# A change to a kernel

A Trainium2 kernel in Tile for eight cores. Each change is traced through the code before it is run; then its result is given, and at the end why.

## The inputs

From the reference program:

~~~python
kernel_name = 'mk_seq_preln_d1_jaxref_r8_f33dcc'
~~~

The reference program's inputs, by name, type and shape, before any split over the cores:

~~~text
L0_attn_X: bfloat16 [1, 2048, 256]
L0_attn_ln_g: bfloat16 [256]
L0_attn_ln_b: bfloat16 [256]
L0_attn_Wq: bfloat16 [256, 256]
L0_attn_bq: bfloat16 [256]
L0_attn_Wk: bfloat16 [256, 256]
L0_attn_bk: bfloat16 [256]
L0_attn_Wv: bfloat16 [256, 256]
L0_attn_bv: bfloat16 [256]
L0_attn_Wo: bfloat16 [256, 256]
L0_attn_bo: bfloat16 [256]
L0_ffn_SU_ug: bfloat16 [256]
L0_ffn_SU_dp: bfloat16 [1024]
L0_ffn_Wscale_ug: bfloat16 [2048]
L0_ffn_Wscale_dp: bfloat16 [256]
L0_ffn_W_up: bfloat16 [1024, 256]
L0_ffn_W_gate: bfloat16 [1024, 256]
L0_ffn_W_down: bfloat16 [256, 1024]
~~~

## The kernel

This version passes the check below.

~~~python
import itertools
import numpy as np
import ml_dtypes
import concourse.bass as bass
from concourse import mybir
dt = mybir.dt
AF = mybir.ActivationFunctionType
ALU = mybir.AluOpType
AX = mybir.AxisListType
BF, F32, I32 = dt.bfloat16, dt.float32, dt.int32
G = [list(range(8))]
NEG = -1.0e9
EPS = 1e-5
MARGIN = 280.0
KEYS = 64
PACE = 40
LMAX = 1e30
def _had(n):
    h = np.array([[1.0]], np.float32)
    while h.shape[0] < n:
        h = np.block([[h, h], [h, -h]])
    return h
def _blk(a):
    return a.reshape(2, 128, 256).transpose(1, 0, 2).reshape(128, 512)
_CW = {}
NC0 = 128 * 3 + 2
def _consts():
    p = np.arange(128)
    tri = np.where(p[:, None] > p[None, :], NEG, 0.0)
    hm = np.zeros((128, 2), np.float32)
    for h in range(2):
        for o in (0, 64):
            hm[o + 16 * h:o + 16 * h + 16, h] = 1.0
            hm[o + 32 + h, h] = 1.0
    half = np.concatenate([np.eye(128)[:, 64 * (r % 2):64 * (r % 2) + 64] for r in range(8)], 1)
    parts = [
        ("ident", np.eye(128)),
        ("tri", tri),
        ("maskq", np.concatenate([tri.T[:, 0:64]] * 2, 1)),
        ("hm", hm),
        ("maskf", tri.T),
        ("H", _blk(_had(256) / 16.0)),
        ("Hp", _had(128)),
        ("Hn", -_had(128)),
        ("half", half),
    ]
    off = 0
    for n, a in parts:
        _CW[n] = (off, off + a.shape[1])
        off += a.shape[1]
    return np.concatenate([a for _, a in parts], 1).astype(np.float32).astype(ml_dtypes.bfloat16)
def input_shard_spec():
    ax = ("core_a", "core_b", "hbm")
    return {
        "L0_attn_Wq": (None, ax),
        "L0_attn_Wk": (None, ax),
        "L0_attn_Wv": (None, ax),
        "L0_attn_bq": (ax,),
        "L0_attn_bk": (ax,),
        "L0_attn_bv": (ax,),
        "L0_ffn_W_up": (ax, None),
        "L0_ffn_W_gate": (ax, None),
        "L0_ffn_W_down": (ax, None),
        "L0_ffn_Wscale_dp": (ax,),
    }
def kernel(tc, ins, outs):
    nc = tc.nc
    V, A, T, P, SY = nc.vector, nc.scalar, nc.tensor, nc.gpsimd, nc.sync
    I = {k.split("_", 1)[1]: v for k, v in ins.items()}
    out = outs[0]
    cdram = nc.inline_tensor(_consts(), name="consts")
    ncw = cdram.shape[1] - 512
    eng = mybir.EngineType
    with (
        tc.tile_pool(name="sb", bufs=1) as sb,
        tc.tile_pool(name="wk", bufs=2) as wk,
        tc.tile_pool(name="pp", bufs=5) as pp,
        tc.tile_pool(name="psS", bufs=2, space=bass.MemoryType.PSUM) as psS,
        tc.tile_pool(name="psA", bufs=1, space=bass.MemoryType.PSUM) as psA,
        tc.tile_pool(name="psM", bufs=3, space=bass.MemoryType.PSUM) as psM,
    ):
        def m(shape, d, name):
            return psM.tile(shape, d, name=name, tag="m")
        def cc(n, a=None, b=None):
            o, e = _CW[n]
            return cst[:, o + (a or 0): (e if b is None else o + b)]
        def gather(*pairs):
            with tc.collective(replica_groups=G, shared_outs=[d for d, _ in pairs], sems=len(pairs)) as cl:
                incs = [cl.remote_dma_broadcast_einops(d, a, remote_sem=r, repeat="R p f -> S p R f")
                        for r, (d, a) in zip(cl.sems, pairs)]
                for r, inc, (d, _) in zip(cl.sems, incs, pairs):
                    cl.wait_inc(r, inc, acquire=[d])
        xs = sb.tile([128, 2, 256], BF, name="xs")
        xr = I["attn_X"][0].rearrange("(c r j) d -> r c j d", c=4, r=8)
        cst = sb.tile([128, ncw], BF, name="cst")
        gb = sb.tile([128, 2, 2], BF, name="gb")
        wraw = sb.tile([128, 3, 2, 32], BF, name="wraw")
        braw = sb.tile([1, 3, 32], BF, name="braw")
        with tc.manual_schedule(engines={eng.SP, eng.Activation}):
            pid = SY.partition_id()
            for t in range(2):
                SY.dma_start(xs[:, t, :], xr[bass.ds(pid, 1), 2 * t:2 * t + 2].rearrange("r c j d -> (r c) j d"))
            A.dma_start(cst[:, 0:NC0], cdram[:, 0:NC0])
            A.dma_start(gb[:, 0, :], I["attn_ln_g"].rearrange("(k p) -> p k", p=128))
            A.dma_start(gb[:, 1, :], I["attn_ln_b"].rearrange("(k p) -> p k", p=128))
            for i, n in ((1, "k"), (0, "q")):
                A.dma_start(wraw[:, i], I[f"attn_W{n}"].rearrange("(k p) c -> p k c", p=128))
            wsu = sb.tile([128, 2, 1], BF, name="wsu")
            wn = sb.tile([128, 2, 256], BF, name="wn")
            wsd = sb.tile([32, 1], BF, name="wsd")
            wd = sb.tile([32, 1024], BF, name="wd")
            su = sb.tile([128, 2], BF, name="su")
            sd = sb.tile([128, 8], BF, name="sd")
            x4 = sb.tile([64, 2, 256], BF, name="x4")
            bob = sb.tile([128, 256], BF, name="bob")
            wo = sb.tile([128, 2, 256], BF, name="wo")
            wqk = sb.tile([128, 2, 128], BF, name="wqk")
            brow = sb.tile([1, 128], BF, name="brow")
            hs = sb.tile([128, 64], BF, name="hs")
            SY.dma_start(wsu[:], I["ffn_Wscale_ug"].rearrange("(g r p) -> p g r", g=2, r=8)[:, :, bass.ds(pid, 1)])
            SY.dma_start(wn[:, 0, :], I["ffn_W_up"][:, :])
            SY.dma_start(wn[:, 1, :], I["ffn_W_gate"][:, :])
            SY.dma_start(wsd[:], I["ffn_Wscale_dp"].rearrange("(p o) -> p o", o=1))
            SY.dma_start(wd[:], I["ffn_W_down"][:, :])
            for i, n in ((1, "k"), (0, "q"), (2, "v")):
                SY.dma_start(braw[:, i, :], I[f"attn_b{n}"].rearrange("(o c) -> o c", o=1))
            SY.dma_start(cst[:, NC0:ncw], cdram[:, NC0:ncw])
            SY.dma_start(wraw[:, 2], I["attn_Wv"].rearrange("(k p) c -> p k c", p=128))
            SY.dma_start(su[:], I["ffn_SU_ug"].rearrange("(k p) -> p k", p=128))
            SY.dma_start(sd[:], I["ffn_SU_dp"].rearrange("(k p) -> p k", p=128))
            SY.dma_start(bob[:], I["attn_bo"].rearrange("(o d) -> o d", o=1).to_broadcast([128, 256]))
            SY.dma_start(x4[:].unsqueeze(1), xr[bass.ds(pid, 1), 2:4].rearrange("r c j d -> j r c d"))
            SY.dma_start(hs[:].unsqueeze(1), cdram[:, ncw:ncw + 512].rearrange("p (r n) -> p r n", r=8)[:, bass.ds(pid, 1), :])
            SY.dma_start(wo[:], I["attn_Wo"].rearrange("(k p) d -> p k d", p=128))
        warm = sb.tile([128, 512], BF, name="warm")
        onesr = sb.tile([1, 128], BF, name="onesr")
        onec = sb.tile([128, 1], BF, name="onec")
        gbf = sb.tile([128, 2, 2], F32, name="gbf")
        bcol = sb.tile([128, 3], F32, name="bcol")
        hmf = sb.tile([128, 2], F32, name="hmf")
        bvb = sb.tile([128, 32], F32, name="bvb")
        nb = sb.tile([128, 2, 256], BF, name="nb")
        xnT = sb.tile([128, 2, 2, 2, 64], BF, name="xnT")
        xa = [sb.tile([128, 8, 2, 64], BF, name=f"xa{c}") for c in range(2)]
        xa23 = sb.tile([128, 8, 2, 2, 64], BF, name="xa23")
        mhalf = sb.tile([128, 1], F32, name="mhalf")
        qT = [sb.tile([128, 512], BF, name=f"qT{c}") for c in range(4)]
        kT = [sb.tile([128, 2, 512], BF, name=f"kT{c}") for c in range(4)]
        va = [sb.tile([128, 4, 2, 32], BF, name=f"va{c}") for c in range(4)]
        cm = [sb.tile([128, 4, 128], BF, name=f"cm{c}") for c in range(4)]
        kz = sb.tile([128, 2, KEYS], BF, name="kz")
        xb01 = sb.tile([128, 256], F32, name="xb01")
        xb = sb.tile([64, 2, 256], F32, name="xb")
        flg = sb.tile([128, 4, 8], F32, name="flg")
        ans = [sb.tile([128, 8, 32], BF, name=f"an{c}") for c in range(4)]
        rcv = [sb.tile([128, 8, 32], BF, name=f"rcv{c}") for c in range(4)]
        fl = sb.tile([128, 2], BF, name="fl")
        flall = sb.tile([128, 8, 2], BF, name="flall")
        wall = sb.tile([128, 8, 768], BF, name="wall")
        oall = {c: sb.tile([128 if c == 0 else 64, 8, 256], BF, name=f"oall{c}") for c in (0, 2)}
        oal = sb.tile([64, 8, 2, 128], BF, name="oal")
        def tok(c, k):
            return xa[c][:, :, k, :] if c < 2 else xa23[:, :, c - 2, k, :]
        def clear(c):
            P.memset(va[c][:], 0.0)
            P.memset(va[c][:, :, :, 16:17], 1.0)
            P.memset(cm[c][:], 0.0)
        mvs = [sb.tile([128, 2], F32, name=f"mv{t}") for t in range(2)]
        rss = [sb.tile([128, 1], F32, name=f"rs{t}") for t in range(2)]
        def stats(t):
            st = wk.tile([128, 6], F32, name="st")
            V.bn_stats(st[:], xs[:, t, :])
            V.bn_aggr(mvs[t][:], st[:])
            ve = wk.tile([128, 1], F32, name="ve")
            V.tensor_scalar(ve[:], mvs[t][:, 1:2], 1.0 + EPS, EPS * EPS, ALU.mult, ALU.add)
            P.tensor_tensor(rss[t][:], ve[:], mhalf[:], ALU.pow)
        def normed(t):
            V.tensor_scalar(nb[:, t, :], xs[:, t, :], mvs[t][:, 0:1], rss[t][:], ALU.subtract, ALU.mult)
            if t == 0:
                V.tensor_copy(gbf[:], gb[:])
            else:
                biases()
            pt = m([128, 2, 2, 64], BF, "pt")
            for k in range(2):
                T.transpose(pt[:, k].rearrange("p c n -> p (c n)"), nb[:, t, 128 * k:128 * k + 128], cc("ident"))
            return pt
        def own(t, pt):
            for k in range(2):
                V.tensor_scalar(xnT[:, t, :, k, :], pt[:, k], gbf[:, 0, k:k + 1], gbf[:, 1, k:k + 1], ALU.mult, ALU.add)
            if t == 0:
                with tc.collective(replica_groups=G, shared_outs=[xa[0][:], xa[1][:]], sems=2) as cl:
                    for c in range(2):
                        inc = cl.remote_dma_broadcast_einops(
                            xa[c][:].rearrange("p R k n -> p R (k n)"), xnT[:, 0, c].rearrange("p k n -> p (k n)"),
                            remote_sem=cl.sems[c], repeat="R p f -> S p R f")
                    for c in range(2):
                        cl.wait_inc(cl.sems[c], inc, acquire=[xa[c][:]])
            else:
                gather((xa23[:].rearrange("p R c k n -> p R (c k n)"), xnT[:, 1].rearrange("p c k n -> p (c k n)")))
        def biases():
            pb_ = m([128, 33], F32, "pbias")
            T.matmul(pb_[:, 0:1], lhsT=brow[:], rhs=onesr[:, 0:1], start=True, stop=True)
            T.matmul(pb_[:, 1:33], lhsT=onesr[:], rhs=braw[:, 2, :], start=True, stop=True)
            V.tensor_copy(bcol[:, 0:1], pb_[:, 0:1])
            V.tensor_scalar(bcol[:, 1:3], hmf[:], pb_[:, 0:1], None, ALU.mult)
            V.tensor_copy(bvb[:], pb_[:, 1:33])
        def proj(c):
            p = m([128, 512], F32, "pj")
            for k in range(2):
                T.matmul(p[:], lhsT=wqk[:, k, :], rhs=tok(c, k), start=k == 0, stop=k == 1)
            return p
        def evac_k(c, p):
            masked(kT[c][0:64], p[64:128], 512)
        def masked(dst, src, n):
            V.scalar_tensor_tensor(dst, src.unsqueeze(1).to_broadcast([64, 2, n]), bcol[64:128, 0:1],
                                   hmf[64:128].unsqueeze(2).to_broadcast([64, 2, n]), ALU.add, ALU.mult)
        def evac_q(c, p):
            V.tensor_scalar(qT[c][:], p[:], bcol[:, 0:1], None, ALU.add)
        def proj_max(c):
            mx = wk.tile([128, 4, 2], F32, name="mx")
            pm = m([128, 4, 2, KEYS], F32, "pm")
            for j in range(4):
                T.matmul(pm[:, j], lhsT=qT[c][:, 128 * j:128 * j + 128], rhs=kz[:], start=True, stop=True)
            V.tensor_reduce(mx[:], pm[:], axis=AX.X, op=ALU.max)
            set_shift(c, mx)
        def set_shift(c, mx):
            V.tensor_scalar(cm[c][:, :, 32:34], mx[:], -1.0, -MARGIN, ALU.mult, ALU.add)
        def first_chunk(pt1):
            half = [slice(0, 256), slice(256, 512)]
            p = [m([128, 256], F32, f"p0{e}") for e in range(2)]
            for e in range(2):
                for k in range(2):
                    T.matmul(p[e][:], lhsT=wqk[:, k, :], rhs=xa[0][:, 4 * e:4 * e + 4, k, :], start=k == 0, stop=k == 1)
            masked(kz[0:64], p[0][64:128, 0:KEYS], KEYS)
            V.tensor_scalar(qT[0][:, half[0]], p[0][:], bcol[:, 0:1], None, ALU.add)
            A.activation(qT[0][:, half[1]], p[1][:], AF.Identity, bias=bcol[:, 0:1])
            own(1, pt1)
            clear(1)
            ph1 = prep_hup()
            A.copy(suf[:], su[:])
            for h in range(2):
                evac_k0(p, 0, h)
            pm = [psS.tile([128, 256], F32, name=f"pm0{e}", tag="S") for e in range(2)]
            mx = [wk.tile([128, 2, 2], F32, name=f"mx0{e}") for e in range(2)]
            for j in range(4):
                o = pm[j // 2][:, 128 * (j % 2):128 * (j % 2) + 128]
                T.matmul(o, lhsT=qT[0][:, 128 * j:128 * j + 128], rhs=kz[:].rearrange("p h n -> p (h n)"), start=True, stop=j > 0)
                if j == 0:
                    T.matmul(o, lhsT=cc("ident"), rhs=cc("maskq"), start=False, stop=True)
            p1 = proj(1)
            for e in range(2):
                V.tensor_reduce(mx[e][:], pm[e][:].rearrange("p (j h n) -> p j h n", j=2, h=2), axis=AX.X, op=ALU.max)
                V.tensor_scalar(cm[0][:, 2 * e:2 * e + 2, 32:34], mx[e][:], -1.0, -MARGIN, ALU.mult, ALU.add)
            evac_k0(p, 1, 0)
            A.activation(qT[1][:], p1[:], AF.Identity, bias=bcol[:, 0:1])
            evac_k0(p, 1, 1)
            for e in range(2):
                ps = psS.tile([128, 256], F32, name=f"ps0{e}", tag="S")
                for j in range(2):
                    T.matmul(ps[:, 128 * j:128 * j + 128], lhsT=cm[0][:, 2 * e + j, :], rhs=cc("ident"), start=True, stop=True)
                V.tensor_copy(qT[0][32:64, half[e]], ps[32:64])
            return p1, ph1
        def evac_k0(p, e, h):
            A.activation(kT[0][0:64, h, 256 * e:256 * e + 256], p[e][64:128], AF.Identity,
                         bias=bcol[64:128, 1 + h:2 + h], scale=hmf[64:128, h:h + 1])
        def proj_shift(c):
            ps = m([128, 4, 128], F32, "ps")
            for j in range(4):
                T.matmul(ps[:, j, :], lhsT=cm[c][:, j, :], rhs=cc("ident"), start=True, stop=True)
            pf = ps[32:64].rearrange("p j n -> p (j n)")
            V.tensor_copy(qT[c][32:64], pf)
            shifted.add(c)
        def project(c):
            for k in range(2):
                yield 262, 0
                if k == 0:
                    p = m([128, 512], F32, "pj")
                T.matmul(p[:], lhsT=wqk[:, k, :], rhs=tok(c, k), start=k == 0, stop=k == 1)
            evac_q(c, p)
            yield from values(c)
            yield 270, 1
            proj_max(c)
            yield 270, 2
            proj_shift(c)
            yield 0, 1
            evac_k(c, p)
            keyed.add(c)
        def values(c):
            for j in range(4):
                if j % 2 == 0:
                    yield 210, 0
                if j == 0:
                    pv = m([128, 4, 32], F32, "pv")
                for e in range(2):
                    po = pv[64 * e:64 * e + 64, j, :]
                    for k in range(2):
                        T.matmul(po, lhsT=tok(c, k)[:, 2 * j + e, :],
                                 rhs=wraw[:, 2, k, :], start=k == 0, stop=k == 1)
            V.tensor_tensor(va[c][:, :, :, 0:16], pv[:].rearrange("p j (h r) -> p j h r", h=2),
                            bvb[:].rearrange("p (h r) -> p h r", h=2).unsqueeze(1).to_broadcast([128, 4, 2, 16]), ALU.add)
        accs, Ss, prs, done = {}, {}, {}, {}
        shifted, keyed = {0}, {0, 1}
        def span(c, kb):
            return max(0, 128 * (kb - 4 * c))
        def parts(c, kb):
            if kb == 4 * c + 2:
                return [(kb, 256, 256), (kb + 1, 384, 128)]
            return [(kb, span(c, kb), span(c, kb))]
        def first(c, kb):
            return min(p[2] for p in parts(c, kb))
        def scores(c, kb):
            assert c in shifted
            S = Ss[c, kb] = psS.tile([128, 2, 512], F32, name="S", tag="S")
            for b, q0, o in parts(c, kb):
                kc, kj = b // 4, b % 4
                assert kc in keyed
                if c == 0 and kb == 0:
                    for e in (0, 256):
                        for h in range(2):
                            T.matmul(S[:, h, e:e + 256], lhsT=kT[0][:, h, 0:128], rhs=qT[0][:, e:e + 256], start=True, stop=True)
                    continue
                for h in range(2):
                    T.matmul(S[:, h, o:o + 512 - q0], lhsT=kT[kc][:, h, 128 * kj:128 * kj + 128], rhs=qT[c][:, q0:512],
                             start=True, stop=kb != 14)
                    if kb == 14:
                        T.matmul(S[:, h, o:o + 128], lhsT=cc("ident"), rhs=cc("tri"), start=False, stop=True)
        def exps(c, kb):
            o = first(c, kb)
            pr = prs[c, kb] = pp.tile([128, 2, 512], BF, name="pr")
            A.activation(pr[:, :, o:512], Ss.pop((c, kb))[:, :, o:512], AF.Exp, scale=0.25)
            if 4 * c <= kb < 14:
                n = len(parts(c, kb))
                v = pr[:, :, o:o + 128 * n].rearrange("p h (b i) -> p h b i", b=n)
                P.affine_select(out=v, in_=v, pattern=[[0, 2], [0, n], [1, 128]],
                                compare_op=ALU.is_ge, fill=zero, base=0, channel_multiplier=-1)
        def av(c, kb):
            if kb == 0:
                accs[c] = psA.tile([128, 4, 2, 17], F32, name="acc", tag="acc")
                T.matmul(accs[c][:].rearrange("p j h r -> p (j h r)"), lhsT=warm[:, 0:128], rhs=warm[:, 0:136], start=True, stop=True)
            pr = prs.pop((c, kb))
            for b, q0, o in parts(c, kb):
                for j in range(q0 // 128, 4):
                    for h in range(2):
                        T.matmul(accs[c][:, j, h, :], lhsT=pr[:, h, o - q0 + 128 * j:o - q0 + 128 * j + 128], rhs=va[b // 4][:, b % 4, h, 0:17],
                                 start=False, stop=True, skip_group_check=True)
            done[c] = done.get(c, 0) + 1
            if done[c] == 4 * c + 3:
                rl = wk.tile([128, 4, 2], F32, name="rl")
                V.reciprocal(rl[:], accs[c][:, :, :, 16])
                for e in range(2):
                    V.tensor_tensor(ans[c][:].rearrange("p (j e) (h r) -> p j e h r", e=2, h=2)[:, :, e], accs[c][:, :, :, 0:16],
                                    rl[:].unsqueeze(3).to_broadcast([128, 4, 2, 16]), ALU.mult)
                V.tensor_scalar(flg[:, c].rearrange("p (s h) -> p s h", h=2), accs[c][:, :, :, 16], LMAX, None, ALU.is_le)
                send(c)
        def send(c):
            with tc.collective(replica_groups=G, shared_outs=[rcv[c][:]], sems=1) as cl:
                (r,) = cl.sems
                inc = cl.remote_dma_broadcast_einops(rcv[c][:], ans[c][:], remote_sem=r, rearrange="R p S f -> S p R f")
                cl.wait_inc(r, inc, acquire=[rcv[c][:]])
        def own_flags():
            V.tensor_reduce(fl[:, 0:1], flg[:].rearrange("p c s -> p (c s)"), axis=AX.X, op=ALU.min)
            V.tensor_copy(fl[:, 1:2], fl[:, 0:1])
        wsuf = sb.tile([128, 2, 1], F32, name="wsuf")
        suf = sb.tile([128, 2], F32, name="suf")
        wdf = sb.tile([32, 1], F32, name="wdf")
        wsc = sb.tile([128, 2, 256], BF, name="wsc")
        wds = sb.tile([32, 1024], BF, name="wds")
        wT = sb.tile([128, 2, 256], BF, name="wT")
        wdt = sb.tile([128, 8, 32], BF, name="wdt")
        mine = sb.tile([128, 768], BF, name="mine")
        def prep_scale():
            A.copy(wsuf[:], wsu[:])
            for g in range(2):
                A.activation(wsc[:, g, :], wn[:, g, :], AF.Copy, scale=wsuf[:, g, :])
            A.mul(wdf[:], wsd[:], 1.0 / 32)
            A.activation(wds[:], wd[:], AF.Copy, scale=wdf[:])
        def prep_up():
            pw = m([128, 2, 2, 128], BF, "pw")
            for k in range(2):
                for g in range(2):
                    T.transpose(pw[:, k, g, :], wsc[:, g, 128 * k:128 * k + 128], cc("ident"))
            V.tensor_copy(wT[:], pw[:].rearrange("p k g n -> p k (g n)"))
        def prep_down():
            pd = m([128, 8, 32], BF, "pd")
            for j in range(8):
                T.transpose(pd[:, j, :], wds[:, 128 * j:128 * j + 128], cc("ident")[0:32, 0:32])
            V.tensor_copy(wdt[:], pd[:])
        def prep_hup():
            ph1 = psA.tile([128, 2, 256], F32, name="ph1", tag="acc")
            for k in range(2):
                for j in range(2):
                    T.matmul(ph1[:, k, :], lhsT=cc("H", 256 * j + 128 * k, 256 * j + 128 * k + 128), rhs=wT[:, j, :],
                             start=j == 0, stop=j == 1)
            return ph1
        def evac_hup(ph1):
            for k in range(2):
                V.tensor_scalar(mine[:, 256 * k:256 * k + 256], ph1[:, k, :], suf[:, k:k + 1], None, ALU.mult)
        def hdown():
            for lo in range(0, 8, 2):
                yield 300, 0
                if lo == 0:
                    ph = m([128, 8, 32], F32, "ph")
                prep_hdown(ph, lo, lo + 2)
        def prep_hdown(ph, lo, hi):
            h8 = _had(8)
            for i in range(lo, hi):
                for j in range(8):
                    T.matmul(ph[:, i, :], lhsT=cc("Hp" if h8[i, j] > 0 else "Hn"), rhs=wdt[:, j, :],
                             start=j == 0, stop=j == 7)
            if hi == 8:
                V.tensor_tensor(mine[:, 512:768].rearrange("p (i o) -> p i o", i=8), ph[:],
                                sd[:].unsqueeze(2).to_broadcast([128, 8, 32]), ALU.mult)
        def gate_up(dst, c0, lo, hi, u):
            for i in range(lo, hi):
                for k in range(2):
                    T.matmul(dst[:, i - lo, :], lhsT=wall[:, i, 256 * k + c0:256 * k + c0 + 128], rhs=u[:, k, :],
                             start=k == 0, stop=k == 1)
        def down(po, zs, lo, hi):
            for i in range(lo, hi):
                T.matmul(po[:], lhsT=zs[:, i - lo, :], rhs=wall[:, :, 512 + 32 * i:544 + 32 * i], start=i == 0, stop=i == 7)
        DOWN, OUT, SEND = (261, 1), (0, 2), (0, 3)
        def tail(cs, last, with_flags=False):
            nt, c = 64 * len(cs), cs[0]
            hot = heat if last else (lambda n: None)
            res = xb01[:] if c == 0 else xb[:, c - 2, :]
            yield 70 * len(cs), 0
            if last:
                px = m([nt, 256], F32, "px")
                for i, r in enumerate((x4[:, c - 2, :], bob[0:nt, :])):
                    T.matmul(px[:], lhsT=cc("ident")[0:nt, 0:nt], rhs=r, start=i == 0, stop=False)
            pa = m([128, 2, nt], F32, "pa")
            for k in range(2):
                for e, ce in enumerate(cs):
                    T.matmul(pa[:, k, 64 * e:64 * e + 64], lhsT=rcv[ce][:, 4 * k:4 * k + 4, :].rearrange("p r f -> p (r f)"),
                             rhs=hs[:], start=True, stop=True)
            aT = wk.tile([128, 2, nt], BF, name="aT")
            V.tensor_copy(aT[:], pa[:])
            yield 262, 2 - int(last)
            if not last:
                px = m([nt, 256], F32, "px")
            for k in range(2):
                T.matmul(px[:], lhsT=aT[:, k, :], rhs=wo[:, k, :], start=k == 0 and not last, stop=k == 1)
            x2 = wk.tile([nt, 256], F32, name="x2")
            st = wk.tile([nt, 6], F32, name="st2")
            if last:
                V.bn_stats(st[:], px[:])
            else:
                V.tensor_tensor(x2[:], px[:], res, ALU.add)
                V.bn_stats(st[:], x2[:])
            mv = wk.tile([nt, 2], F32, name="mv2")
            V.bn_aggr(mv[:], st[:])
            rs = wk.tile([nt, 1], F32, name="rs2")
            ve = wk.tile([nt, 1], F32, name="ve2")
            V.tensor_scalar(ve[:], mv[:, 1:2], EPS, None, ALU.add)
            yield 0, 2
            P.tensor_tensor(rs[:], ve[:], mhalf[0:nt, :], ALU.pow)
            yield 0, 1
            n = wk.tile([nt, 256], BF, name="n")
            if last:
                V.tensor_scalar(n[:], px[:], mv[:, 0:1], None, ALU.subtract)
                dg = wk.tile([nt, nt], BF, name="dg")
                V.tensor_scalar(dg[:], cc("ident")[0:nt, 0:nt], rs[:], None, ALU.mult)
            else:
                V.tensor_scalar(n[:], x2[:], mv[:, 0:1], rs[:], ALU.subtract, ALU.mult)
            yield 70 * len(cs), 1
            hot(3)
            pn = m([128, 2, nt], F32 if last else BF, "pn")
            for k in range(2):
                if last:
                    T.matmul(pn[:, k, :], lhsT=n[:, 128 * k:128 * k + 128], rhs=dg[:], start=True, stop=True)
                else:
                    T.transpose(pn[:, k, :], n[:, 128 * k:128 * k + 128], cc("ident")[0:nt, 0:nt])
            u = wk.tile([128, 2, nt], BF, name="u")
            V.tensor_copy(u[:], pn[:])
            if last:
                V.tensor_copy(x2[:], px[:])
                pgs = [psS.tile([128, 4, 64], F32, name=f"pgl{f}", tag="S") for f in range(2)]
                pus = [m([128, 4, 64], F32, f"pul{f}") for f in range(2)]
                sil = [wk.tile([128, 4, 64], BF, name=f"sil{f}") for f in range(2)]
                z = [wk.tile([128, 4, 64], BF, name=f"zl{f}") for f in range(2)]
                yield 0, 0
                for f in range(2):
                    gate_up(pgs[f], 128, 4 * f, 4 * f + 4, u)
                    A.activation(sil[f][:], pgs[f][:], AF.Silu)
                for f in range(2):
                    gate_up(pus[f], 0, 4 * f, 4 * f + 4, u)
                yield 0, 0
                for f in range(2):
                    V.tensor_tensor(z[f][:], sil[f][:], pus[f][:], ALU.mult)
                osl = [wk.tile([64, 128], BF, name=f"osl{f}") for f in range(2)]
                pol = [psS.tile([64, 128], F32, name=f"pol{f}", tag="S") for f in range(2)]
                for f in range(2):
                    for i in range(8):
                        T.matmul(pol[f][:], lhsT=z[i // 4][:, i % 4, :], rhs=wall[:, 4 * f:4 * f + 4, 512 + 32 * i:544 + 32 * i],
                                 start=i == 0, stop=i == 7)
                    V.tensor_tensor(osl[f][:], pol[f][:], x2[:, 128 * f:128 * f + 128], ALU.add)
                with tc.collective(replica_groups=G, shared_outs=[oal[:]], sems=2) as cl:
                    for f in range(2):
                        inc = cl.remote_dma_broadcast_einops(oal[:, :, f, :], osl[f][:], remote_sem=cl.sems[f], repeat="R p f -> S p R f")
                    for f in range(2):
                        cl.wait_inc(cl.sems[f], inc, acquire=[oal[:, :, f, :]])
                return
            z = wk.tile([128, 8, nt], BF, name="z")
            R = len(cs)
            w = 8 // R
            for r in range(R):
                i0 = w * r
                yield 270, 1 - r
                pg = m([128, w, nt], F32, "pg")
                gate_up(pg[:, 0:w // 2], 128, i0, i0 + w // 2, u)
                yield 270, 0
                gate_up(pg[:, w // 2:w], 128, i0 + w // 2, i0 + w, u)
                yield 270, 1
                th = wk.tile([128, w, nt], F32, name="th")
                A.activation(th[:], pg[:], AF.Tanh, scale=0.5)
                pup = m([128, w, nt], F32, "pup")
                gate_up(pup[:, 0:w // 2], 0, i0, i0 + w // 2, u)
                yield 270, 0
                z1 = wk.tile([128, w, nt], F32, name="z1")
                V.scalar_tensor_tensor(z1[:], th[:], 1.0, pg[:], ALU.add, ALU.mult)
                gate_up(pup[:, w // 2:w], 0, i0 + w // 2, i0 + w, u)
                yield 0, 1
                V.scalar_tensor_tensor(z[:, i0:i0 + w, :], z1[:], 0.5, pup[:], ALU.mult, ALU.mult)
            for i in range(0, 8, 2):
                yield DOWN if i == 0 else (262, 0)
                if i == 0:
                    po = m([nt, 256], F32, "po")
                down(po, z[:, i:i + 2], i, i + 2)
            yield OUT
            os_ = wk.tile([nt, 256], BF, name="os")
            V.tensor_tensor(os_[:], po[:], x2[:], ALU.add)
            yield SEND
            if c == 3:
                gather((oal[:].rearrange("p r f d -> p r (f d)"), os_[:]))
                return
            gather((oall[c][:], os_[:]), *([(flall[:], fl[:])] if with_flags else []))
            for e, ce in enumerate(cs):
                SY.dma_start(out[0, 512 * ce:512 * ce + 512].rearrange("(r j) d -> j r d", r=8), oall[c][64 * e:64 * e + 64])
        def fallback():
            for c in range(4):
                evac_q(c, proj(c))
                part = wk.tile([128, 4, 2, 4], F32, name="part")
                V.memset(part[:], NEG)
                for j in range(4):
                    for b in range(c + 1):
                        w = 512 if b < c else 128 * (j + 1)
                        for h in range(2):
                            pm = m([128, 512], F32, "pmf")
                            T.matmul(pm[:, 0:w], lhsT=qT[c][:, 128 * j:128 * j + 128], rhs=kT[b][:, h, 0:w],
                                     start=True, stop=b < c)
                            if b == c:
                                T.matmul(pm[:, w - 128:w], lhsT=cc("ident"), rhs=cc("maskf"), start=False, stop=True)
                            V.tensor_reduce(part[:, j, h, b:b + 1], pm[:, 0:w], axis=AX.X, op=ALU.max)
                mx = wk.tile([128, 4, 2], F32, name="mx")
                V.tensor_reduce(mx[:], part[:], axis=AX.X, op=ALU.max)
                set_shift(c, mx)
                proj_shift(c)
            for c in range(4):
                done[c] = 0
                for kb in range(4 * c + 3):
                    scores(c, kb)
                    exps(c, kb)
                    av(c, kb)
                if c:
                    run(tail([0, 1] if c == 1 else [c], False))
        def run(*gs):
            for _ in itertools.chain(*gs):
                pass
        def heat(n):
            w = psA.tile([128, 512], F32, name="heat", tag="acc")
            for _ in range(n):
                T.matmul(w[:], lhsT=warm[:, 0:128], rhs=warm[:], start=True, stop=True)
        zero = P.to_reg(0.0)
        with tc.manual_schedule(engines={eng.PE, eng.Activation, eng.DVE, eng.Pool}):
            V.memset(warm[:], 0.0)
            V.memset(wqk[:], 0.0)
            V.memset(brow[:], 0.0)
            V.memset(brow[:, 96:98], 1.0)
            V.memset(kz[:], 0.0)
            for c in range(2):
                V.memset(kT[c][64:128], 0.0)
            P.memset(mhalf[:], -0.5)
            P.memset(onesr[:], 1.0)
            P.memset(onec[:], 1.0)
            clear(0)
            for c in range(2, 4):
                P.memset(kT[c][64:128], 0.0)
            heat(12)
            stats(0)
            for i in (1, 0):
                A.copy(wqk[:, :, 64 * i:64 * i + 32], wraw[:, i])
            prep_scale()
            own(0, normed(0))
            heat(2)
            V.tensor_copy(hmf[:], cc("hm"))
            stats(1)
            prep_up()
            heat(4)
            for i in (1, 0):
                V.tensor_copy(brow[:, 64 * i:64 * i + 32], braw[:, i, :])
            pt1 = normed(1)
            p1, ph1 = first_chunk(pt1)
            proj_max(1)
            scores(0, 0)
            evac_hup(ph1)
            run(values(0))
            clear(2)
            clear(3)
            P.tensor_tensor(xb01[:], xs[:, 0, :], bob[:], ALU.add)
            P.tensor_tensor(xb[:], x4[:], bob[0:64].unsqueeze(1).to_broadcast([64, 2, 256]), ALU.add)
            steps = [(c, kb) for c in range(4) for kb in range(4 * c + 3)]
            def unit(f, cost, *a):
                yield cost, 0
                f(*a)
            chains = [
                [0, 0, unit(proj_shift, 270, 1)],
                [0, 0, unit(evac_k, 0, 1, p1)],
                [1, 5, project(2)],
                [4, 6, values(1)],
                [5, 9, unit(prep_down, 300)],
                [7, 13, hdown()],
                [13, 13, unit(gather, 0, (wall[:], mine[:]))],
                [11, 16, project(3)],
                [25, 40, tail([2], False)],
                [14, 40, tail([0, 1], False, True)],
            ]
            nxt = {id(g): next(g[2]) for g in chains}
            late, lag = [], (3, 2)
            room = 0
            for n, (c, kb) in enumerate(steps):
                if n + 1 < len(steps):
                    scores(*steps[n + 1])
                exps(c, kb)
                room = min(room, 100) + 1.66 * (512 - first(c, kb)) + 52 + PACE
                if n + 1 < len(steps):
                    room -= sum(1.03 * (512 - q0) for _, q0, _ in parts(*steps[n + 1]))
                for q in [q for q in late if n - q >= (lag[steps[q][1]] if steps[q][1] < 2 else 1 + (steps[q][1] >= 4 * steps[q][0]))]:
                    av(*steps[q])
                    room -= sum(0.36 * (512 - q0) for _, q0, _ in parts(*steps[q]))
                    late.remove(q)
                late.append(n)
                for g in chains:
                    while nxt[id(g)] is not None and n >= g[0]:
                        cost, gap = nxt[id(g)]
                        if gap:
                            g[0] = max(g[0], n + gap) if g[0] <= n else g[0]
                            nxt[id(g)] = (cost, 0)
                            continue
                        if cost and room < cost / 2 and n < g[1]:
                            break
                        room -= cost
                        nxt[id(g)] = next(g[2], None)
            for q in late:
                av(*steps[q])
            own_flags()
            def finish(g, *stop):
                while nxt[id(g)] is not None and nxt[id(g)] not in stop:
                    nxt[id(g)] = next(g[2], None)
            for g in chains[:-2] + chains[-1:]:
                finish(g, SEND)
            finish(chains[-2], DOWN, OUT, SEND)
            t3 = tail([3], True)
            next(t3)
            next(t3)
            run(chains[-1][2])
            next(t3)
            finish(chains[-2], OUT, SEND)
            next(t3)
            next(t3)
            finish(chains[-2])
            f1 = wk.tile([128, 1], BF, name="f1")
            V.tensor_reduce(f1[:], flall[:, :, 0], axis=AX.X, op=ALU.min)
            next(t3)
            pfl = psA.tile([1, 1], F32, name="pfl", tag="acc")
            T.matmul(pfl[:], lhsT=f1[:], rhs=onec[:], start=True, stop=True)
            fi = wk.tile([1, 1], I32, name="fi")
            V.tensor_scalar(fi[:], pfl[:], 127.5, None, ALU.is_lt)
            next(t3)
            run(t3)
        bad = nc.values_load(fi[0:1, 0:1], min_val=0, max_val=1)
        with tc.If(bad > 0):
            fallback()
        SY.dma_start(out[0, 1536:2048].rearrange("(r j) d -> j r d", r=8), oal[:].rearrange("p r f d -> p r (f d)"))
~~~

## The check

Each version is built for the chip and then run in the instruction-level simulator with its race detector on. The run must end, and the outputs must be finite and agree with the reference within bounds. A version can fail by a data race, a semaphore race, a deadlock, NaN or inf, wrong values, a read of memory that it has not written, or a refusal by the build. The simulator fills memory that was never written with NaN and refuses most reads of bytes that still belong to an earlier tile. Tile gives a tile its slot at its first write; tiles of one tag take their slots in the order in which the code first writes them, while other ready work may be reordered; a deadlock over slots is found when the kernel is built.

## Change 1, to the kernel above

~~~diff
--- before.py
+++ after.py
@@ -13,7 +13,7 @@
 EPS = 1e-5
 MARGIN = 280.0
 KEYS = 64
-PACE = 40
+PACE = 200
 LMAX = 1e30
 def _had(n):
     h = np.array([[1.0]], np.float32)
~~~

### Trace

1. The only hunk sets `PACE = 40` to 200. `PACE` appears once, in `room = min(room, 100) + 1.66 * (512 - first(c, kb)) + 52 + PACE`. No shape or buffer changes. What moves is how early each generator in `chains` is emitted between the attention steps, and so the order on the PE, DVE, Activation and Pool queues, the order of first writes in tag `m` (three PSUM slots), and when `gather` calls are issued.

2. Numbers per step. `steps` has 36 entries: c=0 is n=0..2, c=1 is 3..9, c=2 is 10..20, c=3 is 21..35. A full step adds 850+252, loses 527 for scores and 184 for one `av`, so nets about 391 (231 before).

3. First trips.
   - n=0: 1102-395=707, `proj_shift(1)` leaves 437, `evac_k(1)` follows.
   - n=1: 594, both 262 pieces of `project(2)`, 70 left.
   - n=2 and 3: one 210 piece each. n=4: `proj_max(2)`, first half of `values(1)`. n=5: its second half, `prep_down`. n=6: `proj_shift(2)`, forced past deadline 5. n=7: `evac_k(2)`.

   Do the asserts hold? `scores(2,0)` is emitted at n=9, when 2 is already in `shifted` and `keyed`. `va[1]` is complete at n=5, and `av(1,4)` comes at n=9.

4. Middle. `hdown` emits one piece at n=7, two at n=8, none at n=9 (room -89), the last at n=10. Is `wdt` ready? `prep_down` was emitted at n=5. The `gather` of `wall` still has start 13, after `mine[:, 512:768]` is written at n=10 and after `evac_hup`. `project(3)`: `p` at 11, values at 12, room 122 < 135 at 13, `proj_max` at 14, shift at 16, `evac_k(3)` at 17. `scores(3,0)` comes at n=20, so its asserts hold.

5. Can `tail([0, 1])` read something early? It starts at 14; `send(1)` happens in `av(1,6)` at n=11. Its `gate_up` comes after n=21, past the `wall` gather. `tail([2])` starts at 25; step 20 has lag 2, so `send(2)` is at n=22.

6. The sharp question: `own_flags()` writes `fl` only after the loop, and `tail([0, 1], False, True)` gathers `fl` after `SEND`. Does the bigger budget carry it there inside the loop? Its gaps sum to 17, so with unlimited room it would end at n=31, a read of unwritten `fl`. The budget must be walked.
   - n=14: 140 piece; n=16: 262; n=18 and 19: the zero-cost pieces.
   - n=20: room 65 < 70, blocked. n=21: 140.
   - n=22: two 270; n=23: two 270; n=24: zero piece, then 54 < 135.
   - n=25: `tail([2])` takes 70, then one 270. n=26: 270. n=27: 262 for `tail([2])`, then 270. n=28: 270. n=29: zero piece, `DOWN` delayed to 30.
   - n=30: 261 and 262. n=31: 262. n=32: `tail([2])` takes two 270, room -122.
   - n=33: about 401, `tail([2])` takes 270, leaving about 131, the threshold for the fourth `down`.

   If that goes at 33, `OUT` falls at 35 and `SEND` would wait until 38. If at 34, `OUT` waits until 36. The last n is 35, so the gather stays outside the loop by about three steps.

7. The loop can strip a gap, `nxt[id(g)] = (cost, 0)`, so `finish` may miss its stop. If `SEND` is stripped, `finish(g, SEND)` issues the gather, but `own_flags()` stands before it; `run(chains[-1][2])` then finds an empty generator. If `OUT` is stripped, `finish` emits `os_` and stops at `SEND`. For `tail([2])`, `DOWN` is stripped at n=35, so its `down` matmuls run before `t3` and stop at `OUT`. Only order changes.

8. Slots of tag `m`, three. n=4: `p`, `pm`, `pv`. n=5: `p`, `pv`, `pd`, with `pm` already reduced. n=14: `p`, `pm`, `pa`. n=16: `p`, `ps`, `px`. n=27: `pg`, `pup`, `px`, the last read by DVE at once. n=33: `po`, `pg`, `pup`. After the loop: `po` of `tail([2])`, `px` and `pa` of `t3`; `pa` is copied at once, and `po` is read by `finish(chains[-2])` before `pn`. No fourth tile waits on one whose PE writes come later.

9. `wk` tags with two slots: only two tails overlap; by `t3`'s `u`, `n` and `x2` writes, the first tail's readers are already queued. The `acc` order (`av(3,0)` at 24, last `av` of c=2 at 22) does not depend on `room`. Cross-engine waits are generated by Tile from the emitted accesses.

10. Weighing: the riskiest access is the gather of `fl`; `own_flags()` before every reachable `SEND` closes it, and the walk leaves margin. A pass is forecast.

Verdict before the run: it passes the check (chance of passing: 90 in 100).

### Result

The version read memory that it had not written, or went out of bounds.

~~~text
concourse.bass_interp.WorkerFailure: Worker process crashed during simulation: 1 (exit code 1), 2 (exit code 1), 3 (exit code 1), 4 (exit code 1), 5 (exit code 1), 6 (exit code 1), 8 (exit code 1)
Worker 1 raised RuntimeError: Attempt to read data for sbuf tensor fl_198 (id: 64) accessed memory that's uninitialized
(The other workers' errors are in this exception's `raised`, and on stderr.)
~~~

## Trying a fix

Worker 1 read `fl_198` unwritten: `tail([0, 1], False, True)` gathers `fl` before `own_flags()` writes it. Step 6 names the hazard, but its walk runs late. With `PACE = 200`, n=2 has room 432 and takes both 210 pieces of `project(2)`; by n=8 `hdown` is complete; at n=20 the tail's 140 piece meets room 278. Its last `down` piece goes at n=30, `OUT` waits until 32, and `SEND` until 35. That is the last pass, so the gather is issued inside the loop. The `PACE` line sets this off. A repair must keep the send behind `own_flags()` for any budget. Stopping the loop at `SEND` does so and keeps the 200; the calls after the loop already issue both held sends.

~~~diff
--- before.py
+++ after.py
@@ -641,5 +641,5 @@
                 late.append(n)
                 for g in chains:
-                    while nxt[id(g)] is not None and n >= g[0]:
+                    while nxt[id(g)] not in (None, SEND) and n >= g[0]:
                         cost, gap = nxt[id(g)]
                         if gap:
~~~

`SEND` can no longer be stripped or passed in the loop, so `finish(g, SEND)` stops there and `run(chains[-1][2])` issues the gather after `own_flags()`. Only that gather at n=35 moves; `tail([2])` has reached only `down` by then. No tile or tag order in PSUM changes. The remaining risk is a fault later in the run that the crash hid, such as a race in the shifted order; the slot walk shows none. Chance of passing: 93 in 100.

The patched version passed the check.

The run confirms that holding `SEND` removes the early read of `fl`; the patched version was not run on a chip. The patch cures the fault. It also holds the `oall[0]` send, which needs no flags, behind the last attention work; a separate gather of `fl` after `own_flags()` would keep that overlap. "both held sends": only one is held, as `tail([2])` stops at `down`. "Only that gather at n=35 moves": its two `SY.dma_start(out...)` copies move too.

## Why change 1 failed

A piece of cost 0 is never stopped by the `room` test, since `if cost and room < cost / 2` is false for it; once reached, only its chain's start and its gaps delay it. Before the change the smaller budget alone kept the send behind `own_flags()`; no line of the loop did.

A chip would be harmed (not run): by the code's order the peers receive stale bytes, and `bad` decides on `fallback()` from them.

The trace in hindsight. Step 6 asked the right question and miscounted the answer. It has "n=20: room 65 < 70, blocked". The room is 100 + 889.44 - 527.36 - 184.32 = 277.76. From there its walk runs late: `DOWN` is delayed to 30 where the code gives 28, and `OUT` falls at 35 or 36 where it gives 32. The claimed margin of about three steps does not exist. Unlimited room gives n=31, so the budget had to cost at least five trips. It costs four, and only a written `room` for every trip shows that.

Earlier counts slipped too. Step 3 spreads the 210 pieces over n=2 and 3; both go at 2, so `proj_max(2)` is at 3, both `values(1)` pieces at 4, `proj_shift(2)` at 5 and `evac_k(2)` at 6. In step 4 `hdown` emits two pieces at 7 and two at 8, with room 152.48 against 150 for the last. Step 5's `gate_up` starts at n=21, not after it. Step 7 has `DOWN` of `tail([2])` stripped at n=35; the code strips it at 34 and emits three of the four `down` pieces at 35, the last after the loop. Step 8's slot lists rest partly on those trips. Step 7's cover for a stripped `SEND` and the closure in step 10 hold only for a send issued after the loop, and so fall with step 6.

To carry over. When a pacing constant that decides how early a generator is emitted is raised, write out the budget for every trip up to each piece, of whatever cost, that reads a buffer written after the loop, or give the loop a stop in front of that piece. Once its generator has reached it, a zero-cost piece is held by its chain's start and its gaps alone, never by the budget.
